# A change to a kernel

A Trainium2 kernel in Tile for eight cores. Each change is traced through the code before it is run; then its result is given, and at the end why.

## The inputs

From the reference program:

~~~python
kernel_name = 'mk_adaln_d2_jaxref_r8_a4f2d6'
~~~

The reference program's inputs, by name, type and shape, before any split over the cores:

~~~text
L0_attn_q: bfloat16 [8, 512, 128]
L0_attn_wq: bfloat16 [128, 128]
L0_attn_wk: bfloat16 [128, 128]
L0_attn_wv: bfloat16 [128, 128]
L0_attn_wo: bfloat16 [128, 128]
L0_ffn_uzman_embeddings: bfloat16 [8, 128]
L0_ffn_W1: bfloat16 [8, 128, 512]
L0_ffn_b1: bfloat16 [8, 512]
L0_ffn_W2: bfloat16 [8, 512, 128]
L0_ffn_b2: bfloat16 [8, 128]
L0_ffn_onbellek_durumu: bfloat16 [8]
L0_c: bfloat16 [8, 128]
L0_wmod: bfloat16 [128, 768]
L1_attn_W_qkv: bfloat16 [384, 128]
L1_ffn_W1: bfloat16 [8, 128, 512]
L1_ffn_b1: bfloat16 [8, 512]
L1_ffn_W2: bfloat16 [8, 512, 128]
L1_ffn_b2: bfloat16 [8, 128]
L1_ffn_Wr: bfloat16 [128, 8]
L1_ffn_br: bfloat16 [8]
L1_c: bfloat16 [8, 128]
L1_wmod: bfloat16 [128, 768]
~~~

## The kernel

This version passes the check below.

~~~python
import concourse.bass as bass
import concourse.tile as tile
from concourse import mybir
from concourse.masks import make_identity
F32 = mybir.dt.float32
BF = mybir.dt.bfloat16
FR = mybir.dt.float32r
AF = mybir.ActivationFunctionType
OP = mybir.AluOpType
AX = mybir.AxisListType
ALL = ("core_a", "core_b", "hbm")
BIG = 1.0e30
def input_shard_spec():
    return {
        "L0_attn_q": (ALL, None, None),
        "L0_c": (ALL, None),
        "L1_c": (ALL, None),
    }
def kernel(tc, ins, outs):
    nc = tc.nc
    V, S, G, T = nc.vector, nc.scalar, nc.gpsimd, nc.tensor
    with (
        tc.sbuf_pool(name="const", bufs=1) as cp,
        tc.sbuf_pool(name="work", bufs=2) as wp,
        tc.sbuf_pool(name="att", bufs=4) as ap,
        tc.sbuf_pool(name="hid", bufs=6) as hp,
        tc.psum_pool(name="pbig", bufs=4) as pbig,
        tc.psum_pool(name="pmid", bufs=2) as pmid,
        tc.psum_pool(name="psml", bufs=2) as psml,
    ):
        def big(shape, dt=F32):
            return pbig.tile(shape, dt, tag="b", name="pb_")
        def mid(shape, dt=F32):
            return pmid.tile(shape, dt, tag="b", name="pm_")
        def sml(shape, dt=F32):
            return psml.tile(shape, dt, tag="b", name="ps_")
        every = cp.tile([128, 2, 8, 256], BF, name="every")
        mine = cp.tile([128, 2, 256], BF, name="mine")
        with tc.manual_schedule():
            cT = [cp.tile([128, 1], BF, name=f"cT{l}") for l in range(2)]
            x0 = cp.tile([128, 4, 128], BF, name="x0")
            wmod = [cp.tile([128, 768], BF, name=f"wmod{l}") for l in range(2)]
            wA = [cp.tile([128, 128], BF, name=f"wA{i}") for i in range(4)]
            W1 = [cp.tile([128, 8, 512], BF, name=f"W1_{l}") for l in range(2)]
            W2 = [cp.tile([128, 8, 4, 128], BF, name=f"W2_{l}") for l in range(2)]
            b1sb = [cp.tile([8, 512], BF, name=f"b1sb{l}") for l in range(2)]
            b2sb = [cp.tile([8, 128], BF, name=f"b2sb{l}") for l in range(2)]
            emb = cp.tile([8, 128], BF, name="emb")
            onb = cp.tile([128, 8], BF, name="onb")
            brb = cp.tile([128, 8], BF, name="brb")
            wr = cp.tile([128, 8], BF, name="wr")
            wB = cp.tile([128, 3, 128], BF, name="wB")
            def ld(out, in_):
                nc.sync.dma_start(out=out, in_=in_)
            def load_w(l, hh):
                es = slice(4 * hh, 4 * hh + 4)
                ld(W2[l][:, es], ins[f"L{l}_ffn_W2"][es].rearrange("e (p c) d -> p e c d", c=4))
                ld(W1[l][:, es, :], ins[f"L{l}_ffn_W1"][es].rearrange("e d h -> d e h"))
            ld(cT[0][:], ins["L0_c"][:, :].rearrange("a k -> k a"))
            ld(x0[:], ins["L0_attn_q"][0].rearrange("(p j) d -> p j d", j=4))
            ld(wmod[0][:], ins["L0_wmod"][:, :])
            for i, n in enumerate(["wq", "wk", "wv", "wo"]):
                ld(wA[i][:], ins["L0_attn_" + n][:, :])
            ld(emb[:], ins["L0_ffn_uzman_embeddings"][:, :])
            ld(b1sb[0][:], ins["L0_ffn_b1"][:, :])
            ld(b2sb[0][:], ins["L0_ffn_b2"][:, :])
            ld(onb[:], ins["L0_ffn_onbellek_durumu"][:].unsqueeze(0).to_broadcast([128, 8]))
            load_w(0, 0)
            load_w(0, 1)
            ld(cT[1][:], ins["L1_c"][:, :].rearrange("a k -> k a"))
            ld(wmod[1][:], ins["L1_wmod"][:, :])
            ld(wB[:], ins["L1_attn_W_qkv"].rearrange("(i e) d -> e i d", i=3))
            ld(b1sb[1][:], ins["L1_ffn_b1"][:, :])
            ld(b2sb[1][:], ins["L1_ffn_b2"][:, :])
            ld(brb[:], ins["L1_ffn_br"][:].unsqueeze(0).to_broadcast([128, 8]))
            ld(wr[:], ins["L1_ffn_Wr"][:, :])
            load_w(1, 0)
            load_w(1, 1)
            onesb = cp.tile([128, 128], BF, name="onesb")
            V.memset(onesb[:], 1.0)
            fillsrc = cp.tile([128, 512], BF, name="fillsrc")
            V.memset(fillsrc[:], 0.0)
            eps = cp.tile([128, 1], F32, name="eps")
            V.memset(eps[:], 1e-5)
            dum = cp.tile([128, 1], F32, name="dum")
            S.preload_act_table_set("natural_log_exp_and_others")
            onesr = cp.tile([128, 128], FR, name="onesr")
            V.tensor_copy(onesr[:], onesb[:])
            mone = cp.tile([128, 1], F32, name="mone")
            V.memset(mone[:], -1.0)
            mhalf = cp.tile([128, 4], F32, name="mhalf")
            V.memset(mhalf[:], -0.5)
            half = cp.tile([128, 4], F32, name="half")
            V.memset(half[:], 0.5)
            idf = cp.tile([128, 128], F32, name="idf")
            make_identity(nc, idf[:])
            idb = cp.tile([128, 128], BF, name="idb")
            V.tensor_copy(idb[:], idf[:])
            mod = [None, None]
            def mod_exp(l):
                e1 = cp.tile([128, 1], F32, name=f"e1m{l}")
                S.activation(e1[:], cT[l][:], AF.Exp, scale=-1.0)
                return e1
            def mod_sl_pool(l, e1):
                sf = cp.tile([128, 1], F32, name=f"sf{l}")
                sl = cp.tile([128, 2], BF, name=f"sl{l}")
                G.tensor_scalar(e1[:], e1[:], 1.0, None, OP.add)
                G.tensor_tensor(e1[:], e1[:], mone[:], OP.pow)
                G.tensor_tensor(sf[:], cT[l][:], e1[:], OP.mult)
                G.tensor_copy(sl[:, 0:1], sf[:])
                G.tensor_tensor(sl[:, 1:2], sf[:], sl[:, 0:1], OP.subtract)
                return sl
            def mod_mm(l, sl):
                pm = sml([128, 6, 2])
                for i in range(6):
                    T.matmul(pm[:, i, :], wmod[l][:, i * 128:(i + 1) * 128], sl[:], start=True, stop=True)
                m = cp.tile([128, 6], F32, name=f"mod{l}")
                V.tensor_reduce(m[:], pm[:], AX.X, OP.add)
                V.tensor_scalar(m[:, 1:6:3], m[:, 1:6:3], 1.0, None, OP.add)
                mod[l] = [m, None]
            def mod_g(l):
                m = mod[l][0]
                s2 = cp.tile([128, 2], F32, name=f"s2_{l}")
                gab = cp.tile([128, 2], F32, name=f"gab_{l}")
                g = m[:, 2:6:3]
                V.tensor_scalar(s2[:], g, 0.0, -0.5, OP.is_ge, OP.add)
                V.scalar_tensor_tensor(gab[:], g, -1.0, g, OP.mult, OP.max)
                V.tensor_scalar(gab[:], gab[:], 2.0, 0.5, OP.mult, OP.max)
                V.tensor_tensor(gab[:], gab[:], s2[:], OP.mult)
                mod[l][1] = gab
            def stats(x, mv, j):
                st = ap.tile([128, 6], F32, name="st")
                V.bn_stats(st[:], x[:, j, :])
                V.bn_aggr(mv[:, j, :], st[:])
            def rstd_act(mv, rs, js):
                lnv = wp.tile([128, 4], F32, name="lnv")
                S.activation(lnv[:, js], mv[:, js, 1], AF.Ln, bias=eps[:])
                S.activation(rs[:, js], lnv[:, js], AF.Exp, scale=-0.5)
            def rstd_pool(mv, rs, js):
                G.tensor_scalar(rs[:, js], mv[:, js, 1], 1e-5, None, OP.add)
                G.tensor_tensor(rs[:, js], rs[:, js], mhalf[:, js], OP.pow)
            def xnorm_v(xn, x, mv, rs, j):
                V.tensor_scalar(xn[:, j, :], x[:, j, :], mv[:, j, 0:1], rs[:, j:j + 1], OP.subtract, OP.mult)
            def xnorm_s(xn, x, rs, nmr, j):
                S.activation(xn[:, j, :], x[:, j, :], AF.Identity, bias=nmr[:, j:j + 1], scale=rs[:, j:j + 1])
            def nmr_(mv, rs, nmr, js):
                V.scalar_tensor_tensor(nmr[:, js], mv[:, js, 0], -1.0, rs[:, js], OP.mult, OP.mult)
            def lnset(nm):
                return (wp.tile([128, 4, 2], F32, name=nm + "mv"), wp.tile([128, 4], F32, name=nm + "rs"),
                        wp.tile([128, 4], F32, name=nm + "nmr"))
            def prep_b1(l):
                pb = sml([128, 4, 8], BF)
                for c in range(4):
                    T.transpose(pb[:, c, :], b1sb[l][:].rearrange("e (p c) -> e c p", c=4)[:, c, :], idb[0:8, 0:8])
                t = cp.tile([128, 4, 8], F32, name=f"b1T{l}")
                V.tensor_copy(t[:], pb[:])
                return t
            b2g, W2g = [None, None], [None, None]
            def prep_gb(l, eng, pg=None):
                if pg is None:
                    dg = cp.tile([128, 128], FR, name=f"dg{l}")
                    V.tensor_scalar(dg[:], idf[:], mod[l][1][:, 1:2], None, OP.mult)
                    pg = sml([128, 128])
                    T.matmul(pg[:], onesr[:], dg[:], start=True, stop=True)
                gbb = cp.tile([128, 128], BF, name=f"gbb{l}")
                (S.copy if eng == "s" else V.tensor_copy)(gbb[:], pg[:])
                b2g[l] = cp.tile([8, 128], F32 if l else FR, name=f"b2g{l}")
                W2g[l] = cp.tile([128, 8, 4, 128], BF, name=f"W2g{l}")
                G.tensor_tensor(b2g[l][:], b2sb[l][:], gbb[0:8, :], OP.mult)
                return gbb
            def w2scale(l, gbb, es):
                for e in es:
                    G.tensor_tensor(W2g[l][:, e], W2[l][:, e], gbb[:].unsqueeze(1).to_broadcast([128, 4, 128]), OP.mult)
            def prep_router0():
                embf = cp.tile([8, 2, 128], F32, name="embf")
                G.tensor_copy(embf[:, 0, :], emb[:])
                esq = cp.tile([8, 128], F32, name="esq")
                en = cp.tile([8, 1], F32, name="en")
                G.tensor_tensor(esq[:], embf[:, 0, :], embf[:, 0, :], OP.mult)
                V.tensor_reduce(en[:], esq[:], AX.X, OP.add)
                G.tensor_tensor(en[:], en[:], half[0:8, 0:1], OP.pow)
                G.tensor_scalar(en[:], en[:], 1e-8, None, OP.add)
                G.tensor_tensor(en[:], en[:], mone[0:8, :], OP.pow)
                G.tensor_scalar(embf[:, 1, :], embf[:, 0, :], en[:], None, OP.mult)
                onb01 = cp.tile([128, 8], F32, name="onb01")
                G.tensor_scalar(onb01[:], onb[:], 0.1, None, OP.mult)
                return embf, onb01
            def prep_router0b(embf):
                pe = sml([128, 2, 8])
                for k in range(2):
                    T.transpose(pe[:, k, :], embf[:, k, :], idf[0:8, 0:8])
                rw0 = cp.tile([128, 16], F32, name="rw0")
                V.tensor_copy(rw0[:], pe[:].rearrange("p a b -> p (a b)"))
                return rw0
            mv, rs, nmr = lnset("a0")
            def fill(t, n):
                for _ in range(n):
                    T.matmul(t, onesb[:], fillsrc[:, 0:t.free_size()], start=True, stop=True)
            warm = sml([128, 512])
            fill(warm[:], 9)
            e1 = mod_exp(0)
            sf0 = cp.tile([128, 1], F32, name="sf0")
            sl = cp.tile([128, 2], BF, name="sl0")
            st = [ap.tile([128, 6], F32, name="st") for _ in range(4)]
            V.bn_stats(st[0][:], x0[:, 0, :])
            V.tensor_scalar(e1[:], e1[:], 1.0, None, OP.add)
            V.bn_stats(st[1][:], x0[:, 1, :])
            V.reciprocal(e1[:], e1[:])
            V.bn_stats(st[2][:], x0[:, 2, :])
            V.tensor_tensor(sf0[:], cT[0][:], e1[:], OP.mult)
            V.bn_stats(st[3][:], x0[:, 3, :])
            V.tensor_copy(sl[:, 0:1], sf0[:])
            V.bn_aggr(mv[:, 0, :], st[0][:])
            V.tensor_tensor(sl[:, 1:2], sf0[:], sl[:, 0:1], OP.subtract)
            for j in range(1, 4):
                V.bn_aggr(mv[:, j, :], st[j][:])
            rstd_act(mv, rs, slice(0, 4))
            pa = sml([128, 128])
            T.matmul(pa[:], wA[0][:], wA[1][:], start=True, stop=True)
            mod_mm(0, sl)
            m0 = mod[0][0]
            warm = mid([128, 512])
            fill(warm[:], 4)
            nmr_(mv, rs, nmr, slice(0, 4))
            xn = wp.tile([128, 4, 128], F32, name="xnf")
            for j in (0, 1):
                xnorm_v(xn, x0, mv, rs, j)
            xnorm_s(xn, x0, rs, nmr, 2)
            xnorm_s(xn, x0, rs, nmr, 3)
            mod_g(0)
            gab0 = mod[0][1]
            A0 = cp.tile([128, 128], FR, name="A0")
            S.activation(A0[:], pa[:], AF.Copy, scale=8.0 ** -0.5)
            wog = cp.tile([128, 128], F32, name="wog")
            dg0 = cp.tile([128, 128], FR, name="dg0")
            hT = wp.tile([128, 512], FR, name="hT0")
            pts = []
            for h in range(2):
                pt = mid([128, 2, 128])
                for jj in range(2):
                    T.transpose(pt[:, jj, :], xn[:, 2 * h + jj, :], idf[:])
                src = pt[:].rearrange("d j p -> d (j p)")
                dst = hT[:, 256 * h:256 * h + 256]
                if h == 0:
                    V.tensor_scalar(dst, src, m0[:, 1:2], m0[:, 0:1], OP.mult, OP.add)
                else:
                    S.activation(dst, src, AF.Identity, bias=m0[:, 0:1], scale=m0[:, 1:2])
            S.activation(wog[:], wA[3][:], AF.Copy, scale=gab0[:, 0:1])
            pv = sml([128, 128], BF)
            T.transpose(pv[:], wA[2][:], idb[:])
            wvT0 = cp.tile([128, 128], FR, name="wvT0")
            V.tensor_copy(wvT0[:], pv[:])
            GT = wp.tile([128, 512], FR, name="GT0")
            hTq = hT[:].rearrange("d (j p) -> d p j", j=4)
            pgs = []
            for q in range(2):
                pg = mid([128, 256])
                T.matmul(pg[:], A0[:], hTq[:, 64 * q:64 * q + 64, :], start=True, stop=True)
                pgs.append(pg)
            S.copy(GT[:, 0:256], pgs[0][:])
            V.tensor_copy(GT[:, 256:512], pgs[1][:])
            V.tensor_scalar(dg0[:], idf[:], gab0[:, 1:2], None, OP.mult)
            pS = []
            def score0(i):
                t = big([128, 512])
                T.matmul(t[:], GT[:, 128 * i:128 * i + 128], hT[:], start=True, stop=True)
                pS.append(t)
            pw = sml([128, 128])
            T.transpose(pw[:], wog[:], idf[:])
            woT = cp.tile([128, 128], F32, name="woT")
            S.copy(woT[:], pw[:])
            pv = mid([128, 4, 128])
            fill(pv[:].rearrange("p a b -> p (a b)"), 2)
            for k in range(2):
                T.matmul(pv[:, k, :], hT[:, k * 128:(k + 1) * 128], wvT0[:], start=True, stop=True)
            score0(0)
            score0(1)
            pgb = sml([128, 128])
            T.matmul(pgb[:], onesr[:], dg0[:], start=True, stop=True)
            gbb0 = prep_gb(0, "s", pgb)
            for k in range(2, 4):
                T.matmul(pv[:, k, :], hT[:, k * 128:(k + 1) * 128], wvT0[:], start=True, stop=True)
            score0(2)
            V0 = wp.tile([128, 4, 128], FR, name="V0")
            P = [None] * 4
            wj = [None] * 4
            Z = [None] * 4
            def soft0(i):
                nm = ap.tile([128, 1], F32, name="nm")
                V.tensor_reduce(nm[:], pS[i][:], AX.X, OP.max, negate=True)
                P[i] = ap.tile([128, 512], FR, name="P0")
                sm = ap.tile([128, 1], F32, name="sm")
                S.activation(P[i][:], pS[i][:], AF.Exp, bias=nm[:], accum_out=sm[:])
                return sm
            def wscale(i, sm):
                rc = ap.tile([128, 1], F32, name="rc")
                V.reciprocal(rc[:], sm[:])
                wj[i] = ap.tile([128, 128], FR, name="wj")
                V.tensor_scalar(wj[i][:], woT[:], rc[:], None, OP.mult)
            def zmat(i, eng):
                pz = mid([128, 4, 128])
                fill(pz[:].rearrange("p a b -> p (a b)"), eng)
                for k in range(4):
                    T.matmul(pz[:, k, :], P[i][:, k * 128:(k + 1) * 128], wj[i][:], start=True, stop=True)
                return pz
            Zt = [wp.tile([128, 4, 2, 128], FR, name="Z") for _ in range(2)]
            def zev(i, pz, eng):
                dst = Zt[i // 2][:, :, i % 2, :]
                if eng == "s":
                    S.copy(dst, pz[:])
                else:
                    V.tensor_copy(dst, pz[:])
            x1 = wp.tile([128, 4, 128], F32, name="x1")
            mvb, rsb, nmrb = lnset("b0")
            def ymat(h):
                py = sml([128, 2, 128])
                for k in range(4):
                    T.matmul(py[:], V0[:, k, :], Zt[h][:, k], start=(k == 0), stop=(k == 3))
                return py
            def x1make(h, py):
                st = [ap.tile([128, 6], F32, name="st") for _ in range(2)]
                for jj in range(2):
                    V.tensor_tensor(x1[:, 2 * h + jj, :], py[:, jj, :], x0[:, 2 * h + jj, :], OP.add)
                for jj in range(2):
                    V.bn_stats(st[jj][:], x1[:, 2 * h + jj, :])
                for jj in range(2):
                    V.bn_aggr(mvb[:, 2 * h + jj, :], st[jj][:])
            s0 = soft0(0)
            S.copy(V0[:], pv[:])
            s1 = soft0(1)
            w2scale(0, gbb0, range(0, 3))
            wscale(0, s0)
            score0(3)
            z0 = zmat(0, 2)
            s2 = soft0(2)
            zev(0, z0, "s")
            wscale(1, s1)
            z1 = zmat(1, 2)
            s3 = soft0(3)
            zev(1, z1, "s")
            wscale(2, s2)
            z2 = zmat(2, 2)
            b1T = [prep_b1(0)]
            wscale(3, s3)
            y0 = ymat(0)
            zev(2, z2, "s")
            z3 = zmat(3, 0)
            x1make(0, y0)
            zev(3, z3, "s")
            lo, hi = slice(0, 2), slice(2, 4)
            rstd_act(mvb, rsb, lo)
            wf = mid([128, 512])
            fill(wf[:], 3)
            y1 = ymat(1)
            e1_1 = mod_exp(1)
            S.preload_act_table_set("gelu_and_others")
            embf, onb01 = prep_router0()
            wf = mid([128, 512])
            fill(wf[:], 1)
            xnb = wp.tile([128, 4, 128], F32, name="xnf")
            xnorm_v(xnb, x1, mvb, rsb, 0)
            xnorm_v(xnb, x1, mvb, rsb, 1)
            x1make(1, y1)
            rstd_pool(mvb, rsb, hi)
            sl1 = mod_sl_pool(1, e1_1)
            w2scale(0, gbb0, range(3, 5))
            def moe_T(l, xn, h, hT, hF, engs):
                m = mod[l][0]
                pt = sml([128, 2, 128])
                for jj in range(2):
                    T.transpose(pt[:, jj, :], xn[:, 2 * h + jj, :], idf[:])
                src = pt[:].rearrange("d j p -> d (j p)")
                c = slice(256 * h, 256 * h + 256)
                V.tensor_scalar(hT[:, c], src, m[:, 4:5], m[:, 3:4], OP.mult, OP.add)
                if l == 0:
                    V.tensor_scalar(hF[:, c], src, m[:, 4:5], m[:, 3:4], OP.mult, OP.add)
                else:
                    S.activation(hF[:, c], src, AF.Identity, bias=m[:, 3:4], scale=m[:, 4:5])
            def up(l, e, hid, hT, h, plan):
                if h is None:
                    for c in range(4):
                        ph = big([128, 512])
                        T.matmul(ph[:], W1[l][:, e].rearrange("d (p c) -> d c p", c=4)[:, c, :], hT[:], start=True, stop=True)
                        act(l, e, c, hid[:, c, :], ph[:], plan[c])
                else:
                    tk = slice(256 * h, 256 * h + 256)
                    for cc in range(2):
                        ph = big([128, 2, 256])
                        for c in range(2):
                            T.matmul(ph[:, c, :], W1[l][:, e].rearrange("d (p c) -> d c p", c=4)[:, 2 * cc + c, :], hT[:, tk], start=True, stop=True)
                        for c in range(2):
                            act(l, e, 2 * cc + c, hid[:, 2 * cc + c, tk], ph[:, c, :], plan[2 * cc + c])
            def act(l, e, c, dst, src, eng):
                b = b1T[l][:, c, e:e + 1]
                if eng == "s":
                    S.activation(dst, src, AF.Gelu if l == 0 else AF.Relu, bias=b)
                else:
                    V.tensor_scalar(dst, src, b, 0.0, OP.add, OP.max)
            def down(l, e, hid, js):
                po = mid([128, len(js), 128])
                for n, j in enumerate(js):
                    for c in range(4):
                        T.matmul(po[:, n, :], hid[:, c, j * 128:(j + 1) * 128], W2g[l][:, e, c, :], start=(c == 0), stop=(c == 3))
                return po
            L1 = {}
            def prep_L1_a(sl1):
                mod_mm(1, sl1)
                mod_g(1)
            def prep_L1_b1():
                L1["dg"] = cp.tile([128, 128], FR, name="dg1")
                V.tensor_scalar(L1["dg"][:], idf[:], mod[1][1][:, 1:2], None, OP.mult)
                L1["wvg"] = cp.tile([128, 128], BF, name="wvg")
                V.tensor_scalar(L1["wvg"][:], wB[:, 2, :], mod[1][1][:, 0:1], None, OP.mult)
            def prep_L1_b2():
                pg = sml([128, 128])
                T.matmul(pg[:], onesr[:], L1["dg"][:], start=True, stop=True)
                pa = sml([128, 128])
                T.matmul(pa[:], wB[:, 0, :], wB[:, 1, :], start=True, stop=True)
                gbb1 = prep_gb(1, "v", pg)
                L1["A"] = cp.tile([128, 128], BF, name="A1")
                V.tensor_scalar(L1["A"][:], pa[:], 128.0 ** -0.5, None, OP.mult)
                return gbb1
            def prep_L1_b3():
                pv = sml([128, 128], BF)
                T.transpose(pv[:], L1["wvg"][:], idb[:])
                L1["wvT"] = cp.tile([128, 128], BF, name="wvT1")
                V.tensor_copy(L1["wvT"][:], pv[:])
                b1T.append(prep_b1(1))
                rb = cp.tile([128, 4, 8], BF, name="rb")
                V.tensor_scalar(rb[:], b1T[1][:], 0.0, None, OP.max)
                L1["rb"] = rb
            def prep_L1_c():
                L1["rw"] = cp.tile([128, 8], F32, name="rw1")
                G.tensor_copy(L1["rw"][:], wr[:])
                L1["br"] = cp.tile([128, 8], F32, name="brf")
                G.tensor_copy(L1["br"][:], brb[:])
                L1["Va"] = wp.tile([128, 4, 136], BF, name="V1")
                G.memset(L1["Va"][:, :, 128:130], 1.0)
            def prep_cd1():
                pc = sml([128, 8])
                for e in range(8):
                    for c in range(4):
                        T.matmul(pc[:, e:e + 1], W2g[1][:, e, c, :], L1["rb"][:, c, e:e + 1], start=(c == 0), stop=(c == 3))
                cT_ = cp.tile([128, 8], F32, name="cT_")
                S.copy(cT_[:], pc[:])
                pc2 = sml([8, 128])
                T.transpose(pc2[:], cT_[:], idf[:])
                L1["pc2"] = pc2
                L1["cE"] = cp.tile([8, 128], F32, name="cE")
            def prep_cd2():
                S.copy(L1["cE"][:], L1["pc2"][:])
                cS = cp.tile([8, 128], F32, name="cS")
                G.tensor_tensor(cS[:], L1["cE"][:], b2g[1][:], OP.add)
                L1["cS"] = cS
            def prep_cd3():
                onesf8 = cp.tile([8, 8], F32, name="onesf8")
                G.memset(onesf8[:], 1.0)
                pc3 = sml([8, 128])
                T.matmul(pc3[:], onesf8[:], L1["cS"][:], start=True, stop=True)
                L1["Cd"] = cp.tile([8, 128], FR, name="Cd")
                V.tensor_tensor(L1["Cd"][:], pc3[:], L1["cE"][:], OP.subtract)
            hTm = wp.tile([128, 512], BF, name="hTm")
            hF = wp.tile([128, 512], F32, name="hF")
            moe_T(0, xnb, 0, hTm, hF, None)
            hids = {}
            for e in range(3):
                hids[e] = hp.tile([128, 4, 512], BF, name="hid")
            up(0, 0, hids[0], hTm, 0, "ssss")
            for j in (2, 3):
                xnorm_v(xnb, x1, mvb, rsb, j)
            up(0, 1, hids[1], hTm, 0, "ssss")
            moe_T(0, xnb, 1, hTm, hF, None)
            rw0 = prep_router0b(embf)
            up(0, 0, hids[0], hTm, 1, "ssss")
            b8 = [128, 4, 8]
            sq = wp.tile([128, 512], BF, name="sq")
            V.tensor_tensor(sq[:], hF[:], hF[:], OP.mult)
            pr = sml([128, 4, 32])
            for j in range(4):
                T.matmul(pr[:, j, 0:16], hF[:, j * 128:(j + 1) * 128], rw0[:], start=True, stop=True)
            pn = sml([128, 4])
            for j in range(4):
                T.matmul(pn[:, j:j + 1], sq[:, j * 128:(j + 1) * 128], onesb[:, 0:1], start=True, stop=True)
            up(0, 1, hids[1], hTm, 1, "ssss")
            nq = wp.tile([128, 4], F32, name="nq")
            V.tensor_copy(nq[:], pn[:])
            G.tensor_tensor(nq[:], nq[:], half[:], OP.pow)
            r = wp.tile([128, 4, 16], F32, name="r")
            V.tensor_copy(r[:], pr[:, :, 0:16])
            prep_L1_a(sl1)
            w2scale(0, gbb0, range(5, 8))
            mn = wp.tile([128, 4], F32, name="mn")
            V.tensor_reduce(mn[:], r[:, :, 0:8], AX.X, OP.min)
            sc = wp.tile(b8, F32, name="sc")
            tmp = wp.tile(b8, F32, name="tmp")
            V.tensor_scalar(nq[:], nq[:], 1e-8, None, OP.add)
            V.tensor_tensor(tmp[:], r[:, :, 0:8], mn[:].unsqueeze(2).to_broadcast(b8), OP.is_equal)
            V.reciprocal(nq[:], nq[:])
            prep_L1_b1()
            V.tensor_tensor(sc[:], r[:, :, 8:16], nq[:].unsqueeze(2).to_broadcast(b8), OP.mult)
            V.tensor_tensor(sc[:], sc[:], onb01[:].unsqueeze(1).to_broadcast(b8), OP.add)
            V.scalar_tensor_tensor(sc[:], tmp[:], -BIG, sc[:], OP.mult, OP.add)
            m1 = wp.tile([128, 4], F32, name="m1")
            V.tensor_reduce(m1[:], sc[:], AX.X, OP.max)
            e1 = wp.tile(b8, F32, name="e1")
            V.tensor_tensor(e1[:], sc[:], m1[:].unsqueeze(2).to_broadcast(b8), OP.is_equal)
            V.scalar_tensor_tensor(sc[:], e1[:], -BIG, sc[:], OP.mult, OP.add)
            m2 = wp.tile([128, 4], F32, name="m2")
            V.tensor_reduce(m2[:], sc[:], AX.X, OP.max)
            e2 = wp.tile(b8, F32, name="e2")
            V.tensor_tensor(m1[:], m1[:], m2[:], OP.subtract)
            V.tensor_tensor(e2[:], sc[:], m2[:].unsqueeze(2).to_broadcast(b8), OP.is_equal)
            w1 = wp.tile([128, 4], F32, name="w1")
            up(0, 2, hids[2], hTm, None, "ssss")
            S.activation(w1[:], m1[:], AF.Tanh, scale=0.5)
            po0 = down(0, 0, hids[0], [0, 1, 2, 3])
            po1 = down(0, 1, hids[1], [0, 1, 2, 3])
            gbb1 = prep_L1_b2()
            hids[3] = hp.tile([128, 4, 512], BF, name="hid")
            up(0, 3, hids[3], hTm, None, "ssss")
            w2 = wp.tile([128, 4], F32, name="w2")
            V.tensor_scalar(w2[:], w1[:], -0.5, 0.5, OP.mult, OP.add)
            V.tensor_scalar(w1[:], w1[:], 0.5, 0.5, OP.mult, OP.add)
            V.tensor_tensor(e2[:], e2[:], w2[:].unsqueeze(2).to_broadcast(b8), OP.mult)
            V.tensor_tensor(e1[:], e1[:], w1[:].unsqueeze(2).to_broadcast(b8), OP.mult)
            w = wp.tile(b8, F32, name="w")
            V.tensor_tensor(w[:], e1[:], e2[:], OP.add)
            prep_L1_c()
            w2scale(1, gbb1, range(8))
            def acc_t(w, js):
                pw_ = sml([8, len(js), 128])
                for n, j in enumerate(js):
                    T.transpose(pw_[:, n, :], w[:, j, :], idf[:])
                wT = wp.tile([8, 4, 128], FR, name="wT")
                V.tensor_copy(wT[:, 0:len(js), :], pw_[:])
                return wT
            def acc_m(wT, cst, js):
                pb = sml([128, len(js), 128])
                for n, j in enumerate(js):
                    T.matmul(pb[:, n, :], wT[:, n, :], cst[:], start=True, stop=True)
                return pb
            def acc_init(w, cst, x, js, acc):
                pb = acc_m(acc_t(w, js), cst, js)
                V.tensor_tensor(acc[:, js[0]:js[-1] + 1, :], pb[:], x[:, js[0]:js[-1] + 1, :], OP.add)
            def combine(po, w, e, js, acc, out=None):
                for n, j in enumerate(js):
                    V.scalar_tensor_tensor((out or acc)[:, j, :], po[:, n, :], w[:, j, e:e + 1], acc[:, j, :], OP.mult, OP.add)
            acc = wp.tile([128, 4, 128], F32, name="acc0")
            x2 = acc
            J4 = [0, 1, 2, 3]
            mvc, rsc, nmrc = lnset("a1")
            for j in J4:
                V.scalar_tensor_tensor(acc[:, j, :], po0[:, j, :], w[:, j, 0:1], x1[:, j, :], OP.mult, OP.add)
            combine(po1, w, 1, J4, acc)
            for e in range(4, 8):
                hids[e] = hp.tile([128, 4, 512], BF, name="hid")
            def dc(e):
                combine(down(0, e, hids[e], J4), w, e, J4, acc)
            up(0, 4, hids[4], hTm, None, "ssss")
            dc(2)
            wT = acc_t(w, J4)
            dc(3)
            up(0, 5, hids[5], hTm, None, "ssss")
            prep_L1_b3()
            dc(4)
            up(0, 6, hids[6], hTm, None, "ssss")
            pb = acc_m(wT, b2g[0], J4)
            V.tensor_tensor(acc[:], pb[:], acc[:], OP.add)
            dc(5)
            up(0, 7, hids[7], hTm, None, "ssss")
            S.preload_act_table_set("natural_log_exp_and_others")
            po = down(0, 6, hids[6], J4)
            combine(po, w, 6, J4, acc)
            po = down(0, 7, hids[7], J4)
            wf = big([128, 512])
            fill(wf[:], 9)
            st = [ap.tile([128, 6], F32, name="st") for _ in range(4)]
            for h in range(2):
                for j in (2 * h, 2 * h + 1):
                    V.scalar_tensor_tensor(acc[:, j, :], po[:, j, :], w[:, j, 7:8], acc[:, j, :], OP.mult, OP.add)
                for j in (2 * h, 2 * h + 1):
                    V.bn_stats(st[j][:], acc[:, j, :])
                for j in (2 * h, 2 * h + 1):
                    V.bn_aggr(mvc[:, j, :], st[j][:])
                rstd_act(mvc, rsc, (lo, hi)[h])
            m1c = mod[1][0]
            xn = wp.tile([128, 4, 128], BF, name="xn1")
            for j in range(2):
                xnorm_v(xn, x2, mvc, rsc, j)
            hT = wp.tile([128, 512], BF, name="hT1")
            pts = []
            for h in range(2):
                if h == 1:
                    xnorm_v(xn, x2, mvc, rsc, 2)
                    xnorm_v(xn, x2, mvc, rsc, 3)
                pt = mid([128, 2, 128], BF)
                for jj in range(2):
                    T.transpose(pt[:, jj, :], xn[:, 2 * h + jj, :], idb[:])
                src = pt[:].rearrange("d j p -> d (j p)")
                dst = hT[:, 256 * h:256 * h + 256]
                if h == 0:
                    S.activation(dst, src, AF.Identity, bias=m1c[:, 0:1], scale=m1c[:, 1:2])
                    wf = big([128, 512])
                    fill(wf[:], 2)
                else:
                    V.tensor_scalar(dst, src, m1c[:, 1:2], m1c[:, 0:1], OP.mult, OP.add)
            GT = wp.tile([128, 512], BF, name="GT1")
            for q in range(2):
                pg = mid([128, 256])
                T.matmul(pg[:], L1["A"][:], hT[:, 256 * q:256 * q + 256], start=True, stop=True)
                (S.copy if q == 0 else V.tensor_copy)(GT[:, 256 * q:256 * q + 256], pg[:])
            Va = L1["Va"]
            pv = mid([128, 4, 128])
            for k in range(4):
                T.matmul(pv[:, k, :], hT[:, k * 128:(k + 1) * 128], L1["wvT"][:], start=True, stop=True)
            S.copy(Va[:, :, 0:128], pv[:])
            x3 = wp.tile([128, 4, 128], F32, name="x3")
            mvd, rsd, nmrd = lnset("b1")
            def scores(h):
                dg = wp.tile([128, 2, 128], BF, name="dgm")
                nm = wp.tile([128, 2], F32, name="nm2")
                for ii in range(2):
                    i = 2 * h + ii
                    t = big([128, 512])
                    T.matmul(t[:], GT[:, 128 * i:128 * i + 128], hT[:], start=True, stop=True)
                    V.tensor_reduce(nm[:, ii:ii + 1], t[:], AX.X, OP.max, negate=True)
                for ii in range(2):
                    V.tensor_scalar(dg[:, ii, :], idb[:], nm[:, ii:ii + 1], None, OP.mult)
                return dg
            def st_mm(h):
                ts = []
                for kk in range(2):
                    t = big([128, 2, 256])
                    for k in range(2):
                        T.matmul(t[:, k, :], hT[:, (2 * kk + k) * 128:(2 * kk + k + 1) * 128], GT[:, 256 * h:256 * h + 256], start=(k == 0), stop=False)
                    ts.append(t)
                return ts
            def dg_exp(h, dg, ts):
                PT = wp.tile([128, 4, 256], BF, name="PT")
                for kk in range(2):
                    T.matmul(ts[kk][:], onesb[:], dg[:].rearrange("p i q -> p (i q)").unsqueeze(1).to_broadcast([128, 2, 256]), start=False, stop=True)
                    S.activation(PT[:, 2 * kk:2 * kk + 2, :], ts[kk][:], AF.Exp)
                return PT
            def pvm(h, PT):
                po = mid([128, 2, 130])
                for ii in range(2):
                    for k in range(4):
                        T.matmul(po[:, ii, :], PT[:, k, 128 * ii:128 * ii + 128], Va[:, k, 0:130], start=(k == 0), stop=(k == 3))
                return po
            def x3make(h, po):
                rc = ap.tile([128, 2], F32, name="rc2")
                st = [ap.tile([128, 6], F32, name="st") for _ in range(2)]
                V.reciprocal(rc[:], po[:, :, 128])
                for ii in range(2):
                    j = 2 * h + ii
                    V.scalar_tensor_tensor(x3[:, j, :], po[:, ii, 0:128], rc[:, ii:ii + 1], x2[:, j, :], OP.mult, OP.add)
                for ii in range(2):
                    V.bn_stats(st[ii][:], x3[:, 2 * h + ii, :])
                for ii in range(2):
                    V.bn_aggr(mvd[:, 2 * h + ii, :], st[ii][:])
            def moe_T2(xn, h, hT, hF):
                m = mod[1][0]
                pt = [sml([128, 128]) for _ in range(2)]
                for jj in range(2):
                    T.transpose(pt[jj][:], xn[:, 2 * h + jj, :], idf[:])
                for o, (ev, es) in ((hT, (0, 1)), (hF, (1, 0))):
                    c = 256 * h + 128 * ev
                    V.tensor_scalar(o[:, c:c + 128], pt[ev][:], m[:, 4:5], m[:, 3:4], OP.mult, OP.add)
                    c = 256 * h + 128 * es
                    S.activation(o[:, c:c + 128], pt[es][:], AF.Identity, bias=m[:, 3:4], scale=m[:, 4:5])
            xn = wp.tile([128, 4, 128], F32, name="xnf")
            hTm = wp.tile([128, 512], BF, name="hTm")
            hF = wp.tile([128, 512], F32, name="hF")
            acc = wp.tile([128, 4, 128], F32, name="acc1")
            wl = wp.tile(b8, F32, name="wl")
            def ln_half(h):
                js = slice(2 * h, 2 * h + 2)
                rstd_act(mvd, rsd, js)
                nmr_(mvd, rsd, nmrd, js)
                xnorm_v(xn, x3, mvd, rsd, 2 * h)
                xnorm_s(xn, x3, rsd, nmrd, 2 * h + 1)
            def route_half(h):
                js = slice(2 * h, 2 * h + 2)
                b4 = [128, 2, 8]
                pr = sml([128, 2, 32])
                for n in range(2):
                    j = 2 * h + n
                    T.matmul(pr[:, n, 0:8], hF[:, j * 128:(j + 1) * 128], L1["rw"][:], start=True, stop=True)
                lg = wp.tile(b4, F32, name="lg")
                V.tensor_tensor(lg[:], pr[:, :, 0:8], L1["br"][:].unsqueeze(1).to_broadcast(b4), OP.add)
                mx = wp.tile([128, 2], F32, name="mx")
                V.tensor_reduce(mx[:], lg[:], AX.X, OP.max)
                V.tensor_tensor(wl[:, js, :], lg[:], mx[:].unsqueeze(2).to_broadcast(b4), OP.is_equal)
            dga = scores(0)
            ta = st_mm(0)
            dgb = scores(1)
            prep_cd1()
            PTa = dg_exp(0, dga, ta)
            tb = st_mm(1)
            PTb = dg_exp(1, dgb, tb)
            prep_cd2()
            poa = pvm(0, PTa)
            x3make(0, poa)
            ln_half(0)
            prep_cd3()
            pob = pvm(1, PTb)
            wf = big([128, 512])
            fill(wf[:], 4)
            moe_T2(xn, 0, hTm, hF)
            x3make(1, pob)
            mv_ = mine[:].rearrange("p h (j d) -> p (h j) d", j=2)
            order = [(h, e) for h in range(2) for e in range(8)]
            hid1 = {}
            def finish_e(n):
                h, e = order[n]
                js = [2 * h, 2 * h + 1]
                po = down(1, e, hid1[n], js)
                for m_, j in enumerate(js):
                    V.scalar_tensor_tensor((mv_ if e == 7 else acc)[:, j, :], po[:, m_, :], wl[:, j, e:e + 1],
                                           (x3 if e == 0 else acc)[:, j, :], OP.mult, OP.add)
            for n, (h, e) in enumerate(order):
                hid1[n] = hp.tile([128, 4, 512], BF, name="hid")
                up(1, e, hid1[n], hTm, h, "sssv")
                if n == 0:
                    route_half(0)
                    ln_half(1)
                if n == 1:
                    moe_T2(xn, 1, hTm, hF)
                if n == 3:
                    route_half(1)
                if n >= 1:
                    finish_e(n - 1)
                if e == 3:
                    js = [2 * h, 2 * h + 1]
                    wT1 = acc_t(wl, js)
                if e == 5:
                    pb1 = acc_m(wT1, L1["Cd"], js)
                    V.tensor_tensor(acc[:, js[0]:js[1] + 1, :], pb1[:], acc[:, js[0]:js[1] + 1, :], OP.add)
            finish_e(15)
        with tc.collective(replica_groups=[list(range(8))], shared_outs=[every[:]], sems=2) as cc:
            incs = []
            for h in range(2):
                incs.append(cc.remote_dma_broadcast_einops(every[:, h], mine[:, h], remote_sem=cc.sems[h], repeat="R p f -> S p R f"))
            for h in range(2):
                cc.wait_inc(cc.sems[h], incs[h], acquire=[every[:, h]])
        for h in range(2):
            nc.sync.dma_start(out=outs[0].rearrange("r (p h j) d -> h p r (j d)", j=2, h=2)[h], in_=every[:, h])
~~~

## The check

Each version is built for the chip and then run in the instruction-level simulator with its race detector on. The run must end, and the outputs must be finite and agree with the reference within bounds. A version can fail by a data race, a semaphore race, a deadlock, NaN or inf, wrong values, a read of memory that it has not written, or a refusal by the build. The simulator fills memory that was never written with NaN and refuses most reads of bytes that still belong to an earlier tile. Tile gives a tile its slot at its first write; tiles of one tag take their slots in the order in which the code first writes them, while other ready work may be reordered; a deadlock over slots is found when the kernel is built.

## Change 1, to the kernel above

~~~diff
--- before.py
+++ after.py
@@ -371,7 +371,10 @@
                     T.transpose(pt[:, jj, :], xn[:, 2 * h + jj, :], idf[:])
                 src = pt[:].rearrange("d j p -> d (j p)")
                 c = slice(256 * h, 256 * h + 256)
-                V.tensor_scalar(hT[:, c], src, m[:, 4:5], m[:, 3:4], OP.mult, OP.add)
+                if h == 0:
+                    S.activation(hT[:, c], src, AF.Identity, bias=m[:, 3:4], scale=m[:, 4:5])
+                else:
+                    V.tensor_scalar(hT[:, c], src, m[:, 4:5], m[:, 3:4], OP.mult, OP.add)
                 if l == 0:
                     V.tensor_scalar(hF[:, c], src, m[:, 4:5], m[:, 3:4], OP.mult, OP.add)
                 else:
@@ -437,18 +440,18 @@
                 L1["Va"] = wp.tile([128, 4, 136], BF, name="V1")
                 G.memset(L1["Va"][:, :, 128:130], 1.0)
             def prep_cd1():
-                pc = sml([128, 8])
+                pc = big([128, 8])
                 for e in range(8):
                     for c in range(4):
                         T.matmul(pc[:, e:e + 1], W2g[1][:, e, c, :], L1["rb"][:, c, e:e + 1], start=(c == 0), stop=(c == 3))
                 cT_ = cp.tile([128, 8], F32, name="cT_")
                 S.copy(cT_[:], pc[:])
+                L1["cT"] = cT_
+            def prep_cd2():
                 pc2 = sml([8, 128])
-                T.transpose(pc2[:], cT_[:], idf[:])
-                L1["pc2"] = pc2
+                T.transpose(pc2[:], L1["cT"][:], idf[:])
                 L1["cE"] = cp.tile([8, 128], F32, name="cE")
-            def prep_cd2():
-                S.copy(L1["cE"][:], L1["pc2"][:])
+                S.copy(L1["cE"][:], pc2[:])
                 cS = cp.tile([8, 128], F32, name="cS")
                 G.tensor_tensor(cS[:], L1["cE"][:], b2g[1][:], OP.add)
                 L1["cS"] = cS
@@ -463,6 +466,13 @@
             hF = wp.tile([128, 512], F32, name="hF")
             moe_T(0, xnb, 0, hTm, hF, None)
             hids = {}
+            def up_c(e, c):
+                ph = big([128, 512])
+                T.matmul(ph[:], W1[0][:, e].rearrange("d (p c) -> d c p", c=4)[:, c, :], hTm[:], start=True, stop=True)
+                act(0, e, c, hids[e][:, c, :], ph[:], "s")
+            def down_j(po, e, j):
+                for c in range(4):
+                    T.matmul(po[:, j, :], hids[e][:, c, j * 128:(j + 1) * 128], W2g[0][:, e, c, :], start=(c == 0), stop=(c == 3))
             for e in range(3):
                 hids[e] = hp.tile([128, 4, 512], BF, name="hid")
             up(0, 0, hids[0], hTm, 0, "ssss")
@@ -513,11 +523,13 @@
             w1 = wp.tile([128, 4], F32, name="w1")
             up(0, 2, hids[2], hTm, None, "ssss")
             S.activation(w1[:], m1[:], AF.Tanh, scale=0.5)
-            po0 = down(0, 0, hids[0], [0, 1, 2, 3])
-            po1 = down(0, 1, hids[1], [0, 1, 2, 3])
             gbb1 = prep_L1_b2()
             hids[3] = hp.tile([128, 4, 512], BF, name="hid")
-            up(0, 3, hids[3], hTm, None, "ssss")
+            po0, po1 = mid([128, 4, 128]), mid([128, 4, 128])
+            for c in range(4):
+                up_c(3, c)
+                for j in (0, 1) if c % 2 == 0 else (2, 3):
+                    down_j((po0, po1)[c // 2], c // 2, j)
             w2 = wp.tile([128, 4], F32, name="w2")
             V.tensor_scalar(w2[:], w1[:], -0.5, 0.5, OP.mult, OP.add)
             V.tensor_scalar(w1[:], w1[:], 0.5, 0.5, OP.mult, OP.add)
@@ -556,37 +568,47 @@
                 hids[e] = hp.tile([128, 4, 512], BF, name="hid")
             def dc(e):
                 combine(down(0, e, hids[e], J4), w, e, J4, acc)
-            up(0, 4, hids[4], hTm, None, "ssss")
-            dc(2)
-            wT = acc_t(w, J4)
-            dc(3)
-            up(0, 5, hids[5], hTm, None, "ssss")
-            prep_L1_b3()
-            dc(4)
-            up(0, 6, hids[6], hTm, None, "ssss")
-            pb = acc_m(wT, b2g[0], J4)
-            V.tensor_tensor(acc[:], pb[:], acc[:], OP.add)
-            dc(5)
-            up(0, 7, hids[7], hTm, None, "ssss")
+            for e in range(4, 8):
+                po = mid([128, 4, 128])
+                for c in range(4):
+                    up_c(e, c)
+                    down_j(po, e - 2, c)
+                combine(po, w, e - 2, J4, acc)
+                if e == 4:
+                    wT = acc_t(w, J4)
+                if e == 5:
+                    prep_L1_b3()
+                if e == 6:
+                    pb = acc_m(wT, b2g[0], J4)
+                    V.tensor_tensor(acc[:], pb[:], acc[:], OP.add)
             S.preload_act_table_set("natural_log_exp_and_others")
             po = down(0, 6, hids[6], J4)
             combine(po, w, 6, J4, acc)
-            po = down(0, 7, hids[7], J4)
+            p7 = [mid([128, 2, 128]), sml([128, 2, 128])]
+            for h in range(2):
+                for n in range(2):
+                    j = 2 * h + n
+                    for c in range(4):
+                        T.matmul(p7[h][:, n, :], hids[7][:, c, j * 128:(j + 1) * 128], W2g[0][:, 7, c, :], start=(c == 0), stop=(c == 3))
             wf = big([128, 512])
             fill(wf[:], 9)
             st = [ap.tile([128, 6], F32, name="st") for _ in range(4)]
+            xn = wp.tile([128, 4, 128], BF, name="xn1")
             for h in range(2):
-                for j in (2 * h, 2 * h + 1):
-                    V.scalar_tensor_tensor(acc[:, j, :], po[:, j, :], w[:, j, 7:8], acc[:, j, :], OP.mult, OP.add)
+                for n in range(2):
+                    j = 2 * h + n
+                    V.scalar_tensor_tensor(acc[:, j, :], p7[h][:, n, :], w[:, j, 7:8], acc[:, j, :], OP.mult, OP.add)
                 for j in (2 * h, 2 * h + 1):
                     V.bn_stats(st[j][:], acc[:, j, :])
                 for j in (2 * h, 2 * h + 1):
                     V.bn_aggr(mvc[:, j, :], st[j][:])
                 rstd_act(mvc, rsc, (lo, hi)[h])
+                if h == 0:
+                    G.tensor_tensor(nmrc[:, lo], mvc[:, lo, 0], rsc[:, lo], OP.mult)
+                    G.tensor_scalar(nmrc[:, lo], nmrc[:, lo], -1.0, None, OP.mult)
             m1c = mod[1][0]
-            xn = wp.tile([128, 4, 128], BF, name="xn1")
-            for j in range(2):
-                xnorm_v(xn, x2, mvc, rsc, j)
+            xnorm_v(xn, x2, mvc, rsc, 0)
+            xnorm_s(xn, x2, rsc, nmrc, 1)
             hT = wp.tile([128, 512], BF, name="hT1")
             pts = []
             for h in range(2):
@@ -625,7 +647,10 @@
                     T.matmul(t[:], GT[:, 128 * i:128 * i + 128], hT[:], start=True, stop=True)
                     V.tensor_reduce(nm[:, ii:ii + 1], t[:], AX.X, OP.max, negate=True)
                 for ii in range(2):
-                    V.tensor_scalar(dg[:, ii, :], idb[:], nm[:, ii:ii + 1], None, OP.mult)
+                    if h == 0:
+                        S.activation(dg[:, ii, :], idb[:], AF.Copy, scale=nm[:, ii:ii + 1])
+                    else:
+                        V.tensor_scalar(dg[:, ii, :], idb[:], nm[:, ii:ii + 1], None, OP.mult)
                 return dg
             def st_mm(h):
                 ts = []
@@ -694,18 +719,16 @@
             dga = scores(0)
             ta = st_mm(0)
             dgb = scores(1)
-            prep_cd1()
             PTa = dg_exp(0, dga, ta)
             tb = st_mm(1)
+            poa = pvm(0, PTa)
             PTb = dg_exp(1, dgb, tb)
-            prep_cd2()
-            poa = pvm(0, PTa)
             x3make(0, poa)
             ln_half(0)
-            prep_cd3()
             pob = pvm(1, PTb)
+            prep_cd1()
             wf = big([128, 512])
-            fill(wf[:], 4)
+            fill(wf[:], 3)
             moe_T2(xn, 0, hTm, hF)
             x3make(1, pob)
             mv_ = mine[:].rearrange("p h (j d) -> p (h j) d", j=2)
@@ -718,6 +741,7 @@
                 for m_, j in enumerate(js):
                     V.scalar_tensor_tensor((mv_ if e == 7 else acc)[:, j, :], po[:, m_, :], wl[:, j, e:e + 1],
                                            (x3 if e == 0 else acc)[:, j, :], OP.mult, OP.add)
+            wT1, pb1 = None, None
             for n, (h, e) in enumerate(order):
                 hid1[n] = hp.tile([128, 4, 512], BF, name="hid")
                 up(1, e, hid1[n], hTm, h, "sssv")
@@ -726,16 +750,19 @@
                     ln_half(1)
                 if n == 1:
                     moe_T2(xn, 1, hTm, hF)
-                if n == 3:
+                    prep_cd2()
+                    prep_cd3()
+                if n == 4:
                     route_half(1)
-                if n >= 1:
-                    finish_e(n - 1)
+                if n >= 2:
+                    finish_e(n - 2)
                 if e == 3:
                     js = [2 * h, 2 * h + 1]
                     wT1 = acc_t(wl, js)
                 if e == 5:
                     pb1 = acc_m(wT1, L1["Cd"], js)
                     V.tensor_tensor(acc[:, js[0]:js[1] + 1, :], pb1[:], acc[:, js[0]:js[1] + 1, :], OP.add)
+            finish_e(14)
             finish_e(15)
         with tc.collective(replica_groups=[list(range(8))], shared_outs=[every[:]], sems=2) as cc:
             incs = []
~~~

### Trace

1. Hunks in order.
- `moe_T`: the `hT` write for h=0 moves from Vector to Scalar; one psml bank is now read by both engines.
- `prep_cd1/2/3`: `pc` moves from psml to pbig; the transpose `pc2` moves into `prep_cd2`; `L1["cT"]` is a new key and `L1["pc2"]` goes.
- `up_c`, `down_j`: new helpers on pbig and a caller's bank.
- po0/po1: `prep_L1_b2` now precedes the down matmuls, which interleave with the up matmuls of expert 3.
- Experts 4 to 7: one interleaved loop replaces `up`/`dc`; `wT`, `prep_L1_b3` and the bias add move.
- Expert 7: its down output splits into one pmid and one psml tile.
- Layer-1 norm: `xn` is allocated earlier, `nmrc[:, lo]` is made on GpSimd, and j=1 is normalised on Scalar.
- `scores`: `dg` for h=0 is built on Scalar.
- Attention tail: `pvm(0)` precedes `dg_exp(1)`; `prep_cd1` follows `pvm(1)`; fill goes from 4 to 3.
- Last loop: `finish_e` lags two trips, `route_half(1)` moves to n=4, and `prep_cd2/3` to n=1.

2. `moe_T`, h=0. `S.activation(hT[:, c], src, AF.Identity, bias=m[:, 3:4], scale=m[:, 4:5])` reads PSUM and writes bf16 SBUF, with [128,1] fp32 pointers. All are legal. Could Scalar and Vector read the `pt` bank together? The Trainium skill's PSUM page says that read against read on one bank and quadrant also collides. Both reads are of one tile, though, and Tile orders two engines on one bank of a tensor. The existing `up(1, ...)` with plan "sssv" has the same form: c=2 on Scalar and c=3 on Vector in one `ph`. The ordering rule closes this.

3. Values in `moe_T`. `out = func(scale*in+bias)` equals the Vector mult then add, and `hF`, which feeds the layer-0 router, stays on Vector. The set then active is `gelu_and_others`; the skill's ScalarE page says cheap functions such as copy and identity sit in every set as filler, and loads are placed before activations that need one.

4. po0/po1, run by hand.
- c=0: `up_c(3,0)`, then `down_j(po0,0,0)` and `down_j(po0,0,1)`.
- c=1: po0 gets j=2,3.
- c=2: `c // 2` is 1, so po1, expert 1, j=0,1.
- c=3: po1 j=2,3.

All eight blocks are written. Does `start` in one block destroy another in the same bank? `down_j` finishes its four-matmul group before the next opens, and the interleaved up matmuls use other banks. A later `start` clears bits but not data, so finished sums stay.

5. `prep_L1_b2` ahead of the downs takes two psml slots. Earlier psml tiles `pr`, `pn` and `pm` have their readers (`V.tensor_copy(r...)`, `V.tensor_copy(nq...)`, `mod_mm`'s reduce) earlier in the code. `pg` is read by `gbb` and `pa` by `L1["A"]`, both inside the call.

6. Loop e=4..7. `down_j(po, e - 2, c)` uses experts 2, 3, 4, 5 with j=c in 0..3. Expert 3 was completed by the previous `up_c(3, c)` trips; expert 5 by trip e=5. Experts 6 and 7 follow after the loop. Every expert is added once: 0 and 1 before, 2 to 5 here, 6 by `combine`, 7 by the split.

7. pmid with two slots: e=4 needs po0 freed by the acc STTs, e=5 needs po1 freed by `combine(po1...)`, and e=6 needs e=4's `combine`. All are earlier in the code, so no wait points forward. The hid pool has six: expert 6 reuses expert 0's slot and expert 7 expert 1's, whose last `down_j` are before `up_c(6, 0)`. pbig: each `ph` is read by its own `act` at once.

8. Closures: `up_c` reads `hTm` and `hids` at call time. `hTm = wp.tile(...)` is rebound only after e=7. `act(0, ...)` uses `b1T[0]`; `prep_L1_b3` appends index 1. `wT` is made at e=4 and used at e=6; `acc` was written before the bias add.

9. Expert 7 split. `p7[0]` covers j=0,1 in pmid, `p7[1]` covers j=2,3 in psml, read as `p7[h][:, n, :]` with j=2h+n. Each is 1 KiB in a bank. The psml slot was last held by `pb` or an earlier tile, read by then. The pmid slot of `p7[0]` was expert 5's, freed by its `combine`.

10. `nmrc`. GpSimd computes `mvc[:, lo, 0]` times `rsc[:, lo]`, then times -1: all SBUF fp32, with no PSUM operand. `xnorm_s(xn, x2, rsc, nmrc, 1)` reads column 1, inside `lo`, with the right sign. Columns 2 and 3 stay unwritten; is one read? j=2,3 use `xnorm_v`, which takes `mv` and `rs`. The GpSimd chain is a tracked dependency, so its waits are emitted.

11. `scores(0)`: `AF.Copy` with a [128,1] scale also appears as `wog`. It needs `nm` from the Vector reduces; Scalar's earlier work, the `GT` and `Va` copies, does not depend on it. There is no cycle.

12. pbig in attention: `scores(0)` takes two and frees them by reduce; `ta` holds two; `scores(1)` takes two freed ones; `tb` takes slots freed by those reduces or by `dg_exp(0)`. `pvm(0, PTa)` between `st_mm(1)` and `dg_exp(1)` writes a pmid bank, so `tb`'s open groups keep their bits. `pc` in pbig comes after `tb`'s banks are read by Exp, and is read by `S.copy(cT_...)`.

13. `prep_cd2` at n=1: `L1["cT"]` was written in `prep_cd1`, `cE` in `prep_cd2`, then `cS`, then `Cd`. The psml order is pt, pt, `pc2`, `pc3`; the two pt tiles are read inside `moe_T2`, `pc2` by `S.copy`, so both slots free in code order. `Cd` is first read at n=5.

14. Lag of two. n=2: `finish_e(0)` writes `acc[:, 0:2]` from `x3`. n=5: `finish_e(3)`, then the `pb1` add on written `acc`. n=9: `finish_e(7)` writes `mv_`, after the add. n=10: `finish_e(8)` writes `acc[:, 2:4]`; n=13 adds `pb1` there; n=15 runs `finish_e(13)`; then 14 and 15 follow. Every index 0..15 occurs once. hid1: trip n reuses n-6's slot, whose down ran at trip n-4.

15. `wl` for h=1 is written at n=4 and first read at n=10; `acc_t` at n=11. `hF` for h=1 was written at n=1. For h=0, `route_half(0)` at n=0 precedes `acc_t` at n=3.

16. Weighing: no slot wait points forward, no tile is read before its write, and the sums are complete. Only small rounding changes reach the layer-1 argmax. The riskiest new access is the shared read of `pt` in `moe_T`, closed by Tile's same-bank ordering of two engines. The forecast is that the version passes.

Verdict before the run: it passes the check (chance of passing: 90 in 100).

### Result

The version passed the check.

## Why change 1 passed

A near version deadlocked:

~~~text
concourse.bass_interp.DeadlockException: Deadlock detected!
Tile ps__1077 (needed by I-1079, InstMatmult from kernel.py::690) is waiting for a slot of tag 'b' of pool 'psml' (bufs=2); all of that tag's slots are held by ps__1069, ps__1076.
If the tiles on a line above must be live at the same time, raise bufs= for their tag or give some of them another tag.
Core 0, ins I-1081, InstActivation from kernel.py::695 deadlocked waiting for instruction I-1079, InstMatmult from kernel.py::690 to complete in instruction I-1081
Core 0, ins I-1082, InstTensorScalarPtr from kernel.py::693 deadlocked waiting for instruction I-1081, InstActivation from kernel.py::695 to complete in instruction I-1082
[cut]
~~~

From that version to this one:

~~~diff
--- before.py
+++ after.py
@@ -441,5 +441,5 @@
                 G.memset(L1["Va"][:, :, 128:130], 1.0)
             def prep_cd1():
-                pc = sml([128, 8])
+                pc = big([128, 8])
                 for e in range(8):
                     for c in range(4):
@@ -447,10 +447,10 @@
                 cT_ = cp.tile([128, 8], F32, name="cT_")
                 S.copy(cT_[:], pc[:])
+                L1["cT"] = cT_
+            def prep_cd2():
                 pc2 = sml([8, 128])
-                T.transpose(pc2[:], cT_[:], idf[:])
-                L1["pc2"] = pc2
+                T.transpose(pc2[:], L1["cT"][:], idf[:])
                 L1["cE"] = cp.tile([8, 128], F32, name="cE")
-            def prep_cd2():
-                S.copy(L1["cE"][:], L1["pc2"][:])
+                S.copy(L1["cE"][:], pc2[:])
                 cS = cp.tile([8, 128], F32, name="cS")
                 G.tensor_tensor(cS[:], L1["cE"][:], b2g[1][:], OP.add)
~~~

The risk is slot lifetime in psml, which has `bufs=2`. `moe_T2` needs both slots at once, through `pt = [sml([128, 128]) for _ in range(2)]`.

In the near version `prep_cd1` also made `pc2` and transposed into it. Its only reader, `S.copy(L1["cE"][:], L1["pc2"][:])`, stood in `prep_cd2`, now called at n=1. `prep_cd1` runs before `moe_T2(xn, 0, ...)`, so `pc2` kept one slot and `pt[0]` took the other. `pt[1]` had none. The message says ps__1077 waits while ps__1069 and ps__1076 hold psml. The waiting matmult, with an activation and a tensor-scalar a few lines below it, is the second transpose of `moe_T2`, so ps__1077 is `pt[1]` and ps__1076, made just before it, is `pt[0]`. The only other psml tile still unread there is `pc2`, so ps__1069 is `pc2`.

Neither holder could be freed. I-1081, an activation, waits for the transpose I-1079. The Scalar reads of `pt[0]` (for `hF`) and of `pc2` come later in code order under `tc.manual_schedule()`.

Here `pc2 = sml([8, 128])`, its transpose and `S.copy(L1["cE"][:], pc2[:])` all stand in `prep_cd2`, after `moe_T2(xn, 1, ...)`. No unread psml tile crosses either `moe_T2` call. Only `cT_`, in SBUF, crosses. Moving `pc` to pbig also takes it out of psml; that move alone was not run, and `pc` was already read at once by `S.copy(cT_[:], pc[:])`.

The deciding rule, slots held until the last read, comes from the code and the message. The near version gave no program for a chip.

The trace in hindsight. Step 13 decided it: it gives the n=1 order "pt, pt, `pc2`, `pc3`" and `S.copy` as the reader that frees `pc2`. It did not ask whether a psml tile stays unread across `moe_T2(xn, 0, ...)`, where the near version stuck; step 16's "no slot wait points forward" covers that only in general. Step 16 names the shared read of `pt` in `moe_T` as riskiest, which is not the place that broke. The result settles the slot doubts of steps 5, 7, 9 and 12 to 14; how the chip treats the shared bank read is not run.

To carry over. When calls that share a two-slot PSUM tag are moved apart, check that each tile's last read is issued before a later call that needs both slots; otherwise carry the value across in SBUF or, as the message puts it, raise `bufs=` or give some of the tiles another tag.
